# A change to a kernel

A Trainium2 kernel in raw Bass. Each change is traced through the code before it is run; then its result is given, and at the end why.

## The inputs

From the reference program:

~~~python
kernel_name = 'mk_perceiver_d1_seqx_r2_8462a0'
~~~

The reference program's inputs, by name, type and shape:

~~~text
x: float32 [8, 64, 512]
ctx_1024: float32 [8, 1601, 512]
mask_BxS2_bk1: bool [8, 1601]
L0_xattn_Wq: float32 [512, 512]
L0_xattn_bq: float32 [512]
L0_xattn_Wk: float32 [512, 512]
L0_xattn_bk: float32 [512]
L0_xattn_Wv: float32 [512, 512]
L0_xattn_bv: float32 [512]
L0_xattn_Wo: float32 [512, 512]
L0_xattn_bo: float32 [512]
L0_attn_Wq: float32 [512, 512]
L0_attn_Wk: float32 [512, 512]
L0_attn_Wv: float32 [512, 512]
L0_attn_Wo: float32 [512, 512]
L0_attn_gate_w: float32 [32]
L0_ffn_weight: float32 [512, 512]
L0_ffn_aux_weight1: float32 [512, 512]
L0_ffn_aux_weight2: float32 [512, 512]
L0_ffn_bias: float32 [512]
~~~

## The kernel

This version passes the check below. Parts that the changes do not touch are left out, as marked.

~~~python
from contextlib import ExitStack
import concourse.bass as bass
import numpy as np
from concourse import mybir
F32 = mybir.dt.float32
F32R = mybir.dt.float32r
BF16 = mybir.dt.bfloat16
F16 = mybir.dt.float16
U8 = mybir.dt.uint8
ALU = mybir.AluOpType
ACT = mybir.ActivationFunctionType
AX = mybir.AxisListType
P = 128
B, LQ, D = 8, 64, 512
S2, S2P = 1601, 1602
H, HD = 16, 32
KC = D // P
T = B * LQ
M = T // P
EPS = 1e-5
# ... lines 21 to 23 left out
NT = -(-S2 // P)
ROWS = [min(P, S2 - P * t) for t in range(NT)]
CHUNK_END = [3, 6, 9, 13]
PAIRS = 4
VRING, PTRING = 8, 3
# ... lines 29 to 34 left out
PIECES = [[], []]
# ... lines 36 to 43 left out
UNIT_PIECES = NT + 8
FIRST_PIECES = 8
SC_RING = 3
# ... lines 47 to 50 left out
def build(nc, xq, ctxT, mask, wqT, wkT, wvT, woT, bq, bk, bv, bo,
          aqT, akT, avT, aoT, gw, f1, f2, f3, fb, cosT, sinT, out):
    attn_dram = nc.dram_tensor("attn_scratch", (KC, P, B, LQ), F32).ap()
    base, loop, pro = ExitStack(), ExitStack(), ExitStack()
    def sb(ctx, name, shape, dt=F32):
        return ctx.enter_context(nc.sbuf_tensor(name, shape, dt))
    def sem(name):
        return base.enter_context(nc.semaphore(name))
    ident = sb(base, "ident", [P, P])
    gate = sb(base, "gate", [P, M])
    half_neg = sb(base, "half_neg", [P, M])
    bank = [base.enter_context(nc.psum_tensor(f"bank{i}", [P, 512], F32)) for i in range(8)]
# ... lines 63 to 81 left out
    o_fin = sb(loop, "o_fin", [64, 2, 2, P])
    o_out = sb(loop, "o_out", [P, 2, 2, LQ])
# ... lines 84 to 87 left out
    xs0 = sb(pro, "xs0", [P, M, D])
    xT0 = sb(pro, "xT0", [P, KC, T])
    w_raw = sb(pro, "w_raw", [P, KC, D])
    st0 = sb(pro, "st0", [P, M, 6])
    mv0 = sb(pro, "mv0", [P, M, 2])
    ve0 = sb(pro, "ve0", [P, M])
    rs0 = sb(pro, "rs0", [P, M])
    gate_u8 = sb(pro, "gate_u8", [P, M, S2], U8)
    q_tmp = sb(pro, "q_tmp", [P, T])
    pro.close()
    prob = sb(loop, "prob", [P, PAIRS, S2])
# ... lines 99 to 131 stand in the diff
    small_in, xq_in, wq_in, wk_in, wv_in = sem("small_in"), sem("xq_in"), sem("wq_in"), sem("wk_in"), sem("wv_in")
    raw_in = [sem(f"raw_in{k}") for k in range(KC)]
    mask_in = sem("mask_in")
    ln_stat, ln_pow, ln_done = sem("ln_stat"), sem("ln_pow"), sem("ln_done")
    pro_mm, pro_ev, q_step, q_done = sem("pro_mm"), sem("pro_ev"), sem("q_step"), sem("q_done")
    w_hi, w_lo = sem("w_hi"), sem("w_lo")
    gate_in, gate_ok = sem("gate_in"), sem("gate_ok")
    x_hi, x_lo = sem("x_hi"), sem("x_lo")
    mask_ok, bias_ok = sem("mask_ok"), sem("bias_ok")
    qbd_zero, qbd_ok = sem("qbd_zero"), sem("qbd_ok")
    pj_done, v_lo = sem("pj_done"), sem("v_lo")
    kf_ok, k_hi, k_lo = sem("kf_ok"), sem("k_hi"), sem("k_lo")
    sc_done, sc_free, nmax_ok = sem("sc_done"), sem("sc_free"), sem("nmax_ok")
    exp_ok, rinv_ok, rb_done, o_scale = sem("exp_ok"), sem("rinv_ok"), sem("rb_done"), sem("o_scale")
    v_hi = sem("v_hi")
    t_done, t_hi, t_lo = sem("t_done"), sem("t_hi"), sem("t_lo")
    pv_done = sem("pv_done")
    o_copy, o_add, o_shift, o_comb, o_ready = (sem("o_copy"), sem("o_add"), sem("o_shift"), sem("o_comb"),
                                               sem("o_ready"))
# ... lines 151 to 164 stand in the diff
            return
        eng.wait_ge(s, n)
    def wait_apart(eng, *counts):
        counts = [(sm_, n if isinstance(n, int) else eng.to_reg(n)) for sm_, n in counts]
        eng.wait_ge(ident_ok, 2)
        for sm_, n in counts:
            wait(eng, sm_, n)
    def piece_base(u):
        return u * UNIT_PIECES + FIRST_PIECES
    def batches(eng, unit):
        unit(0, 0, False)
        unit(0, 1, False)
        with eng.Fori(1, B - 1) as b:
            unit(b, 0, False)
# ... lines 179 to 191 stand in the diff
        sp.dma_start(xs0[:], xq.rearrange("(m p) d -> p m d", p=P)).then_inc(xq_in, 16)
        for dst, src in ((bq_s, bq), (bk_s, bk), (bv_s, bv)):
            sp.dma_start(dst[:], src).then_inc(small_in, 16)
        sp.dma_start(w_raw[:], wqT.rearrange("(k p) n -> p k n", p=P)).then_inc(wq_in, 16)
        def load_chunk(b, c):
            c0, n = CH[c]
            for k in range(KC):
                wait_apart(sp, (x_lo, (b * 4 + c - 1) * KC + k + 1))
                sp.dma_start(x_raw[:, k, 0:n], ctxT[b, k * P:(k + 1) * P, c0:c0 + n]).then_inc(raw_in[k], 16)
        def load_mask(b):
            wait_apart(sp, (bias_ok, b))
            sp.dma_start(mask_u8[:], mask[b].partition_broadcast(P)).then_inc(mask_in, 16)
        load_chunk(0, 0)
        load_mask(0)
        for b in range(B):
            sp.dma_start(gate_u8[64 * (b % 2):64 * (b % 2) + 64, b // 2, :], mask[b, 0:S2].partition_broadcast(64))\
                .then_inc(gate_in, 16)
        sp.wait_ge(pro_mm, M + KC)
        sp.dma_start(w_raw[:], wkT.rearrange("(k p) n -> p k n", p=P)).then_inc(wk_in, 16)
        sp.wait_ge(w_lo, 1)
        sp.dma_start(w_raw[:], wvT.rearrange("(k p) n -> p k n", p=P)).then_inc(wv_in, 16)
        for c in range(1, 4):
            load_chunk(0, c)
# ... lines 215 to 226 stand in the diff
            elif not (isinstance(b, int) and b == 0):
                wait_apart(sp, (o_ready, u))
                store(b - 1, 1)
            if h == 1 and not last:
# ... lines 231 to 251 stand in the diff
        sp.wait_ge(out_done, 16 * M)
    @block.gpsimd
    def _(pool):
        pool.memset(ident[:], 0.0).then_inc(ident_ok, 1)
        pool.wait_ge(ident_ok, 1)
        pool.affine_select(out=ident[:], in_=ident[:], compare_op=ALU.not_equal, fill=1.0, base=0,
                           pattern=[[-1, P]], channel_multiplier=1).then_inc(ident_ok, 1)
# ... lines 259 to 264 left out
        def split_chunk(b, c):
            c0, n = CH[c]
            for k in range(KC):
                pool.wait_ge(x_hi, (b * 4 + c) * KC + k + 1)
                pool.tensor_tensor(x_l[:, k, c0:c0 + n], x_raw[:, k, 0:n], x_h[:, k, c0:c0 + n].bitcast(F32),
                                   ALU.subtract).then_inc(x_lo, 1)
# ... lines 271 to 273 left out
        def make_bias(b):
            wait_apart(pool, (sc_free, b * 32), (mask_ok, b + 1))
            pool.tensor_scalar(mask_b[:], mask_f[:], -FILL, FILL, ALU.mult, ALU.add).then_inc(bias_ok, 1)
# ... lines 277 to 281 left out
        def unit(b, h, last):
            if h == 1 and not last:
                make_mask(b + 1)
                make_bias(b + 1)
                for c in range(4):
                    split_chunk(b + 1, c)
        batches(pool, unit)
        def inv_std(n):
# ... lines 290 to 304 stand in the diff
        for m in range(M):
            act.wait_ge(pro_mm, m + 1)
            act.activation(xT0[:, :, m * P:(m + 1) * P], bank[4 + m][:].rearrange("p (k t) -> p k t", k=KC), ACT.Copy)\
                .then_inc(pro_ev, 1)
        def split_chunk(b, c):
            c0, n = CH[c]
            for k in range(KC):
                act.wait_ge(raw_in[k], (b * 4 + c) * 16 + 16)
                if not (isinstance(b, int) and b == 0):
                    act.wait_ge(pj_done, piece_base(b * 2 - 1) + V_PIECE[1][CHUNK_END[c] - 1] + 1)
                act.activation(x_h[:, k, c0:c0 + n], x_raw[:, k, 0:n], ACT.Copy).then_inc(x_hi, 1)
        split_chunk(0, 0)
        act.wait_ge(wk_in, 16)
        act.activation(wk_h[:], w_raw[:], ACT.Copy).then_inc(w_hi, 1)
        act.wait_ge(wv_in, 16)
        act.activation(wv_h[:], w_raw[:], ACT.Copy).then_inc(w_hi, 1)
        for c in range(1, 4):
            split_chunk(0, c)
        def q_blocks(b, h, u):
            wait(act, sc_done, u * 16)
            for r in range(4):
                for par in range(2):
                    src = 32 * (r % 2) + 64 * par
# ... lines 328 to 357 left out
        def unit(b, h, last):
            u = b * 2 + h
            first = isinstance(b, int) and b == 0 and h == 0
            for s in range(SLOTS):
# ... lines 362 to 374 left out
                if 0 <= s - T_LAG < NT:
                    t = s - T_LAG
                    r = ROWS[t]
                    act.wait_ge(t_done, u * NT + t + 1)
                    wait(act, pv_done, u * NT + t - PTRING + 1 if t >= PTRING else (u - 1) * NT +
                         last_with(NT, t, PTRING) + 1)
                    act.activation(pt[0:r, t % PTRING, :, 0, :], bank[3 + t % SC_RING][0:r, :].rearrange("p (a q) -> p a q", a=PAIRS),
                                   ACT.Copy).then_inc(t_hi, 1)
                if s in K_SLOT[h] and not last:
# ... lines 384 to 386 left out
                    key_hi((c, j, (u + 1) * 8 + K_SEQ.index((c, j))))
                if s == 4 and not first:
                    out_copy(u - 1)
                if s == 6 and not first:
                    out_shift(u - 1)
                if s == 7 and not last:
                    if h == 0:
                        q_blocks(b, 1, u + 1)
                    else:
                        q_blocks(b + 1, 0, u + 1)
# ... lines 397 to 456 stand in the diff
        for m in range(M):
            if m == 0:
                dve.wait_ge(xq_in, 16)
            dve.bn_stats(st0[:, m, :], xs0[:, m, :]).then_inc(ln_stat, 1)
            dve.wait_ge(ln_stat, 3 * m + 1)
            dve.bn_aggr(mv0[:, m, :], st0[:, m, :]).then_inc(ln_stat, 1)
            dve.wait_ge(ln_stat, 3 * m + 2)
            dve.tensor_scalar(ve0[:, m:m + 1], mv0[:, m, 1:2], EPS, None, ALU.add).then_inc(ln_stat, 1)
        for m in range(M):
            dve.wait_ge(ln_pow, m + 2)
            dve.tensor_scalar(xs0[:, m, :], xs0[:, m, :], mv0[:, m, 0:1], rs0[:, m:m + 1],
                              ALU.subtract, ALU.mult).then_inc(ln_done, 1)
        dve.wait_ge(small_in, 48)
        for g in range(KC):
            dve.wait_ge(pro_mm, M + g + 1)
            dve.tensor_scalar(q_tmp[:], bank[g][:], bq_s[:, g:g + 1], XSCALE, ALU.add, ALU.mult).then_inc(q_step, 1)
# ... lines 473 to 475 left out
            dve.tensor_tensor(qT[:, 1, g, :], q_tmp[:], qT[:, 0, g, :].bitcast(F32), ALU.subtract).then_inc(q_done, 1)
            dve.wait_ge(q_done, g + 1)
        dve.wait_ge(gate_in, 16 * B)
        dve.tensor_reduce(gate[:], gate_u8[:], AX.X, ALU.max).then_inc(gate_ok, 1)
        dve.wait_ge(w_hi, 1)
        dve.tensor_tensor(wk_l[:], w_raw[:], wk_h[:].bitcast(F32), ALU.subtract).then_inc(w_lo, 1)
# ... lines 482 to 504 left out
        def score_chunk(u, p, c):
            if p == 0 and c == 0:
                wait(dve, t_done, u * NT)
# ... lines 508 to 510 left out
            dve.tensor_tensor_reduce(prob[:, p, c0:c0 + n], bank[3 + (4 * p + c) % SC_RING][:, 0:n], mask_b[:, c0:c0 + n],
                                     1.0, -3.0e38, ALU.add, ALU.max, smax[:, p, c:c + 1]).then_inc(sc_free, 1)
        def neg_max(u, p):
            dve.wait_ge(sc_free, u * 16 + 4 * p + 4)
            dve.tensor_reduce(nmax[:, p:p + 1], smax[:, p, :], AX.X, ALU.max, negate=True).then_inc(nmax_ok, 1)
        def recip(u, h, p):
# ... lines 517 to 519 left out
            dve.reciprocal(rinv[:, h, p:p + 1], rsum[:, p:p + 1]).then_inc(rinv_ok, 1)
        def out_add(u):
            for j in range(2):
                dve.wait_ge(o_copy, u * 2 + j + 1)
                dve.tensor_tensor(o_sb[:, j, :, 0, :], o_sb[:, j, :, 0, :], o_sb[:, j, :, 1, :], ALU.add).then_inc(o_add, 1)
            dve.wait_ge(o_add, (u + 1) * 2)
# ... lines 526 to 532 stand in the diff
            wait(dve, o_stored[h], b * 16)
            for a in range(2):
                for i in range(2):
# ... lines 536 to 542 stand in the diff
            dve.wait_ge(v_hi, u * NT + s + 1)
            r = ROWS[s]
            pj = bank[pj_bank(s if last else V_PIECE[h][s])]
            dve.tensor_tensor(v[0:r, s % VRING, :, 1, :], pj[0:r, 0:256].rearrange("p (a d) -> p a d", a=PAIRS),
                              v[0:r, s % VRING, :, 0, :].bitcast(F32), ALU.subtract).then_inc(v_lo, 1)
        def unit(b, h, last):
            u = b * 2 + h
            first = isinstance(b, int) and b == 0 and h == 0
            key_pending = None
            for s in range(SLOTS):
                if s < 4:
# ... lines 554 to 556 left out
                    if s > 0:
                        value_lo(u, h, s - 1, last)
# ... lines 559 to 575 left out
                if s in K_SLOT[h] and not last:
                    c, j = K_SLOT[h][s]
                    nb, nh = (b, 1) if h == 0 else (b + 1, 0)
                    i = K_SEQ.index((c, j))
                    key_full(c, j, (u + 1) * 8 + i, piece_base(u) + K_PIECE[h][(c, j)], 2 * nh + j,
                             pj_bank(K_PIECE[h][(c, j)]), nb)
                    key_pending = (c, j, (u + 1) * 8 + i)
                if 0 <= s - T_LAG < NT:
                    t = s - T_LAG
                    r = ROWS[t]
                    dve.wait_ge(t_hi, u * NT + t + 1)
                    dve.tensor_tensor(pt[0:r, t % PTRING, :, 1, :], bank[3 + t % SC_RING][0:r, :].rearrange("p (a q) -> p a q", a=PAIRS),
                                      pt[0:r, t % PTRING, :, 0, :].bitcast(F32), ALU.subtract).then_inc(t_lo, 1)
# ... lines 589 to 675 stand in the diff
        for m in range(M):
            pe.wait_ge(ln_done, m + 1)
            for k in range(KC):
                t = pe.transpose(bank[4 + m][:, k * P:(k + 1) * P], xs0[:, m, k * P:(k + 1) * P], ident[:])
            t.then_inc(pro_mm, 1)
        pe.wait_ge(pro_ev, M)
        pe.wait_ge(wq_in, 16)
        for g in range(KC):
            for k in range(KC):
                q = pe.matmul(bank[g][:], w_raw[:, k, g * P:(g + 1) * P], xT0[:, k, :], start=(k == 0), stop=(k == KC - 1))
# ... lines 686 to 688 left out
        def key_piece(c, j, b, h, bk):
            c0, n = CH[c]
            g = slice((2 * h + j) * P, (2 * h + j + 1) * P)
            if h == 0 and j == 0:
                pe.wait_ge(x_lo, b * 16 + 4 * (c + 1))
# ... lines 694 to 697 left out
            mm_.then_inc(pj_done, 1)
# ... lines 699 to 702 left out
        def bank_free(u, h, i, last):
            if i < 3:
                kind, what = PIECES[1 - h][UNIT_PIECES - 3 + i]
# ... lines 706 to 711 left out
            else:
                kind, what = PIECES[h][i - 3]
# ... lines 714 to 717 left out
        def score_chunk(u, p, c):
# ... lines 719 to 727 left out
            for l in range(2):
                s_ = pe.matmul(bank[3 + i % SC_RING][:, 0:n], q_bd[:, p, 1 - l, :], ks[:, p, c0:c0 + n],
                               start=(l == 0), stop=(l == 1))
            s_.then_inc(sc_done, 1)
        def value_tile(u, h, s, last, parts=((0, 12),)):
# ... lines 733 to 745 left out
        def turn_tile(u, t):
# ... lines 747 to 753 left out
            for p in range(PAIRS):
                t_ = pe.transpose(bank[3 + t % SC_RING][0:r, p * P:(p + 1) * P], prob[:, p, t * P:t * P + r], ident[:])
            t_.then_inc(t_done, 1)
        def product_tile(u, t):
# ... lines 758 to 762 left out
            for p in range(PAIRS):
                o_ = pe.matmul(bank[6 + p // 2][:, 256 * (p % 2):256 * (p % 2) + 256], v[0:r, t % VRING, p, :, :],
# ... lines 765 to 767 left out
        def spread_scales(u, h):
            pe.wait_ge(o_copy, (u + 1) * 2)
            pe.wait_ge(rinv_ok, (u + 1) * PAIRS)
            for p in range(PAIRS):
                r_ = pe.matmul(bank[6][:, p * P:(p + 1) * P], rinv[:, h, p:p + 1].to_broadcast([P, P]), ident[:],
                               start=True, stop=True)
            r_.then_inc(rb_done, 1)
        def unit(b, h, last):
            u = b * 2 + h
            for s in range(SLOTS):
                if s < 4:
# ... lines 779 to 783 left out
                    next(value)
                    score_chunk(u, s, 3)
                    next(value)
                elif s < NT:
                    next(value_tile(u, h, s, last))
                if s in K_SLOT[h] and not last:
                    c, j = K_SLOT[h][s]
                    i = K_PIECE[h][(c, j)]
                    bank_free(u, h, i, last)
                    key_piece(c, j, b if h == 0 else b + 1, 1 - h, pj_bank(i))
                if 0 <= s - T_LAG < NT:
                    turn_tile(u, s - T_LAG)
                if 0 <= s - PV_LAG < NT:
                    product_tile(u, s - PV_LAG)
# ... lines 798 to 883 stand in the diff
           L0_xattn_Wo, L0_xattn_bo, L0_attn_Wq, L0_attn_Wk, L0_attn_Wv, L0_attn_Wo, L0_attn_gate_w, L0_ffn_weight,
           L0_ffn_aux_weight1, L0_ffn_aux_weight2, L0_ffn_bias):
    import concourse.bacc as bacc
    from concourse.bass_utils import run_bass_kernel_spmd
    def tr(a):
        return np.ascontiguousarray(np.asarray(a).T)
    def cols(a):
        return np.ascontiguousarray(np.asarray(a).reshape(KC, P).T)
    ctx = np.asarray(ctx_1024)
    ctxT = np.zeros((B, D, S2P), ctx.dtype)
    ctxT[:, :, :S2] = ctx.transpose(0, 2, 1)
    mask = np.zeros((B, S2P), bool)
    mask[:, :S2] = np.asarray(mask_BxS2_bk1)
    half = HD // 2
# ... lines 898 to 900 left out
    cosT = np.ascontiguousarray(np.tile(np.concatenate([cos, cos], 1), (P // LQ, H)))
    sinT = np.ascontiguousarray(np.tile(np.concatenate([-sin, sin], 1), (P // LQ, H)))
    arrays = {
# ... lines 904 to 909 left out
        "gw": np.ascontiguousarray(np.tile(np.asarray(L0_attn_gate_w), P // HD).reshape(P, 1)),
# ... lines 911 to 919 left out
~~~

## The check

Each version is built for the chip and then run in the instruction-level simulator with its race detector on. The run must end, and the outputs must be finite and agree with the reference within bounds. A version can fail by a data race, a semaphore race, a deadlock, NaN or inf, wrong values, a read of memory that it has not written, or a refusal by the build. The simulator fills memory that was never written with NaN and refuses most reads of bytes that still belong to an earlier tile.

## Change 1, to the kernel above

~~~diff
--- before.py
+++ after.py
@@ -99,33 +99,45 @@
     v = sb(loop, "v", [P, VRING, PAIRS, 2, 64], F32R)
     loop.close()
     tail = ExitStack()
-    bo_s = sb(tail, "bo_s", [P, D])
-    fb_s = sb(tail, "fb_s", [P, D])
+    pads = iter(range(9))
+    def pad(nbytes):
+        return sb(tail, f"pad{next(pads)}", [P, nbytes], U8)
+    w = [None] * 8
+    w[0], w[1] = sb(tail, "w0", [P, KC, D]), sb(tail, "w1", [P, KC, D])
+    w[7] = sb(tail, "w7", [P, KC, D])
+    x1 = sb(tail, "x1", [P, M, D])
+    w[2], w[3] = sb(tail, "w2", [P, KC, D]), sb(tail, "w3", [P, KC, D])
+    aT = sb(tail, "aT", [P, KC, T])
+    pad((KC * S2P - 6 * D * 2) * 4)
+    w[4], w[5], w[6] = (sb(tail, f"w{i}", [P, KC, D]) for i in (4, 5, 6))
+    pad((KC * S2P - 6 * D * 2) * 4)
     cos_s = sb(tail, "cos_s", [P, D])
     sin_s = sb(tail, "sin_s", [P, D])
+    bo_s = sb(tail, "bo_s", [P, D])
     gw_s = sb(tail, "gw_s", [P, 1])
-    w = [sb(tail, f"w{i}", [P, KC, D]) for i in range(8)]
-    aT = sb(tail, "aT", [P, KC, T])
-    x1 = sb(tail, "x1", [P, M, D])
+    pad((KC * 450 - 3 * D - 1) * 4)
+    fb_s = sb(tail, "fb_s", [P, D])
     xn = sb(tail, "xn", [P, M, D])
     xT = sb(tail, "xT", [P, KC, T])
     st1 = sb(tail, "st1", [P, M, 6])
     mv1 = sb(tail, "mv1", [P, M, 2])
     ve1 = sb(tail, "ve1", [P, M])
     rs1 = sb(tail, "rs1", [P, M])
-    y_s = sb(tail, "y_s", [P, 2, D])
+    y_s = sb(tail, "y_s", [P, D])
     qk = sb(tail, "qk", [P, 2, D])
     v_t = sb(tail, "v_t", [P, M, D])
-    rot = sb(tail, "rot", [P, 2, D])
+    rot_s = sb(tail, "rot_s", [P, 2, D])
+    rot_c = sb(tail, "rot_c", [P, 2, D])
     feat = sb(tail, "feat", [P, 2, H, 2, HD])
     featT = sb(tail, "featT", [P, 2, 8, P])
+    causal = sb(tail, "causal", [P, LQ])
+    ones = sb(tail, "ones", [P, HD])
     sc = sb(tail, "sc", [P, H, LQ])
     mx = sb(tail, "mx", [P, H])
-    sm = sb(tail, "sm", [P, H])
-    ri = sb(tail, "ri", [P, H])
     pb = sb(tail, "pb", [P, H, P])
     pbT = sb(tail, "pbT", [P, H, P])
     o_t = sb(tail, "o_t", [P, KC, P])
+    o_r = sb(tail, "o_r", [P, KC, P])
     o_q = sb(tail, "o_q", [P, KC, P])
     tail.close()
     ident_ok = sem("ident_ok")
@@ -151,14 +163,14 @@
     o_stored = [sem("o_stored0"), sem("o_stored1")]
     t_in = sem("t_in")
     tw_in = [sem(f"tw_in{i}") for i in range(8)]
-    at_in = sem("at_in")
-    mm, ev = sem("mm"), sem("ev")
+    at_in, fb_in = sem("at_in"), sem("fb_in")
+    mm, ev_a, ev_v = sem("mm"), sem("ev_a"), sem("ev_v")
     t_stat, t_pow, t_norm = sem("t_stat"), sem("t_pow"), sem("t_norm")
-    rope, feat_ok = sem("rope"), sem("feat_ok")
-    caus, s_sub, s_exp, s_sum, pb_zero, pb_ok = (sem("caus"), sem("s_sub"), sem("s_exp"), sem("s_sum"),
-                                                 sem("pb_zero"), sem("pb_ok"))
-    y_bias, o_sq, a2_ok = sem("y_bias"), sem("o_sq"), sem("a2_ok")
-    res1, res2, pre_tanh, tanh_ok, res3 = (sem("res1"), sem("res2"), sem("pre_tanh"), sem("tanh_ok"), sem("res3"))
+    sin_ok, cos_ok, feat_ok = sem("sin_ok"), sem("cos_ok"), sem("feat_ok")
+    causal_ok, s_max, s_sub, s_exp, pb_zero = (sem("causal_ok"), sem("s_max"), sem("s_sub"), sem("s_exp"),
+                                               sem("pb_zero"))
+    o_step, a2_ok = sem("o_step"), sem("a2_ok")
+    res1, res2, tanh_ok, res3 = sem("res1"), sem("res2"), sem("tanh_ok"), sem("res3")
     out_done = sem("out_done")
     def wait(eng, s, n):
         if isinstance(n, int) and n <= 0:
@@ -179,13 +191,26 @@
             unit(b, 1, False)
         unit(B - 1, 0, False)
         unit(B - 1, 1, True)
-    J_Y1, J_T1, J_ATT = 0, M, 2 * M
-    J_Y2 = J_ATT + 16 * M
-    J_T2 = J_Y2 + M
-    J_F1 = J_T2 + M
-    J_F2, J_F3 = J_F1 + KC, J_F1 + 2 * KC
+    JOBS = [("y1", m, 0) for m in range(M)] + [("t1", 0, 0)] + [("qkv", 0, i) for i in range(3)] + [("t1", 1, 0)]
+    for m in range(M):
+        JOBS += [("feat", m, i) for i in range(4)] + [("score", m, i) for i in range(4)]
+        JOBS += [("qkv", m + 1, i) for i in range(3)] if m < M - 1 else [("y2", n, 0) for n in range(M - 1)]
+        JOBS += [("t1", m + 2, 0)] if m < M - 2 else []
+        JOBS += [("prob", m, i) for i in range(4)] + [("o", m, 0), ("den", m, 0)]
+    JOBS += [("y2", M - 1, 0), ("t2", 0, 0), ("t2", 1, 0), ("f1", 0, 0), ("f1", 0, 1), ("t2", 2, 0), ("t2", 3, 0),
+             ("f1", 1, 0), ("f1", 1, 1)]
+    JOBS += [("f2", hf, i) for hf in range(2) for i in range(2)] + [("f3", m, 0) for m in range(M)]
+    BY_VECTOR = ("y1", "score", "den", "y2", "f3")
     def job(kind, m, i=0):
-        return J_ATT + 16 * m + {"qkv": 0, "feat": 3, "score": 7, "prob": 11, "o": 15}[kind] + i
+        return JOBS.index((kind, m, i))
+    def bank_of(kind, m, i=0):
+        return bank[job(kind, m, i) % 8]
+    def computed(eng, kind, m, i=0):
+        eng.wait_ge(mm, job(kind, m, i) + 1)
+    def emptied(eng, kind, m, i=0):
+        n = job(kind, m, i)
+        vector = kind in BY_VECTOR
+        eng.wait_ge(ev_v if vector else ev_a, sum((j[0] in BY_VECTOR) == vector for j in JOBS[:n + 1]))
     block = base.enter_context(nc.Block())
     @block.sync
     def _(sp):
@@ -215,12 +240,23 @@
         def store(b, h):
             sp.dma_start(attn_dram[2 * h:2 * h + 2, :, b, :].rearrange("g p q -> p g q"), o_out[:, h, :, :])\
                 .then_inc(o_stored[h], 16)
+        tail_w = (woT, aqT, akT, avT, aoT, f1, f2, f3)
+        def load_weight(i):
+            sp.dma_start(w[i][:], tail_w[i].rearrange("(k p) n -> p k n", p=P)).then_inc(tw_in[i], 16)
         def unit(b, h, last):
             u = b * 2 + h
             if h == 1 and not last:
                 load_mask(b + 1)
                 load_chunk(b + 1, 0)
                 load_chunk(b + 1, 1)
+            if last:
+                sp.wait_ge(x_lo, B * 4 * KC)
+                for dst, src in ((cos_s, cosT), (sin_s, sinT), (gw_s, gw)):
+                    sp.dma_start(dst[:], src).then_inc(t_in, 16)
+                sp.dma_start(bo_s[:], bo.partition_broadcast(P)).then_inc(t_in, 16)
+                sp.wait_ge(pj_done, piece_base(u))
+                load_weight(0)
+                load_weight(1)
             if h == 1:
                 wait_apart(sp, (o_ready, u))
                 store(b, 0)
@@ -231,21 +267,16 @@
                 load_chunk(b + 1, 2)
                 load_chunk(b + 1, 3)
         batches(sp, unit)
+        sp.wait_ge(pj_done, piece_base(2 * B - 1) + NT)
+        sp.wait_ge(o_stored[0], 16 * B)
+        sp.wait_ge(o_stored[1], 16 * (B - 1))
+        sp.dma_start(aT[:, :, 0:T - LQ], attn_dram[:, :, 0:B - 1, :].rearrange("k p b q -> p k (b q)")).then_inc(at_in, 16)
+        sp.dma_start(aT[:, 0:2, T - LQ:T], attn_dram[0:2, :, B - 1, :].rearrange("k p q -> p k q")).then_inc(at_in, 16)
+        sp.dma_start(x1[:], xq.rearrange("(m p) d -> p m d", p=P)).then_inc(t_in, 16)
+        for i in range(2, 8):
+            load_weight(i)
         sp.wait_ge(o_ready, 2 * B)
-        store(B - 1, 1)
-        sp.wait_ge(o_stored[0], 16 * B)
-        sp.wait_ge(o_stored[1], 16 * B)
-        sp.dma_start(aT[:], attn_dram.rearrange("k p b q -> p k (b q)")).then_inc(at_in, 16)
-        order = (woT, aqT, akT, avT, aoT, f1, f2, f3)
-        sp.dma_start(w[0][:], order[0].rearrange("(k p) n -> p k n", p=P)).then_inc(tw_in[0], 16)
-        sp.dma_start(x1[:], xq.rearrange("(m p) d -> p m d", p=P)).then_inc(t_in, 16)
-        sp.dma_start(bo_s[:], bo.partition_broadcast(P)).then_inc(t_in, 16)
-        sp.dma_start(fb_s[:], fb.partition_broadcast(P)).then_inc(t_in, 16)
-        sp.dma_start(cos_s[:], cosT).then_inc(t_in, 16)
-        sp.dma_start(sin_s[:], sinT).then_inc(t_in, 16)
-        sp.dma_start(gw_s[:], gw).then_inc(t_in, 16)
-        for i in range(1, 8):
-            sp.dma_start(w[i][:], order[i].rearrange("(k p) n -> p k n", p=P)).then_inc(tw_in[i], 16)
+        sp.dma_start(fb_s[:], fb.partition_broadcast(P)).then_inc(fb_in, 16)
         for m in range(M):
             sp.wait_ge(res3, m + 1)
             sp.dma_start(out[m * P:(m + 1) * P, :], x1[:, m, :]).then_inc(out_done, 16)
@@ -290,15 +321,24 @@
             for m in range(M):
                 pool.wait_ge(t_stat, n * 3 * M + 3 * m + 3)
                 pool.tensor_tensor(rs1[:, m:m + 1], ve1[:, m:m + 1], half_neg[:, m:m + 1], ALU.pow).then_inc(t_pow, 1)
-        pool.wait_ge(at_in, 16)
+        pool.wait_ge(o_ready, 2 * B)
+        pool.memset(causal[:], 0.0).then_inc(causal_ok, 1)
+        pool.memset(ones[:], 1.0).then_inc(causal_ok, 1)
+        for r in range(2):
+            pool.wait_ge(causal_ok, 2 + r)
+            pool.affine_select(out=causal[64 * r:64 * r + 64], in_=causal[64 * r:64 * r + 64], compare_op=ALU.is_ge,
+                               fill=-1e9, base=0, pattern=[[-1, LQ]], channel_multiplier=1).then_inc(causal_ok, 1)
+        pool.wait_ge(causal_ok, 4)
+        inv_std(0)
+        pool.wait_ge(t_pow, M)
         pool.memset(pb[:], 0.0).then_inc(pb_zero, 1)
-        inv_std(0)
-        for m in range(M):
-            pool.wait_ge(ev, job("score", m, 3) + 1)
-            for r in range(2):
-                pool.affine_select(out=sc[64 * r:64 * r + 64], in_=sc[64 * r:64 * r + 64], compare_op=ALU.is_ge,
-                                   fill=-1e9, base=0, pattern=[[0, H], [-1, LQ]], channel_multiplier=1)\
-                    .then_inc(caus, 1)
+        pool.wait_ge(pb_zero, 1)
+        for m in range(M):
+            for i in range(2):
+                emptied(pool, "qkv", m, i)
+                if m > 0:
+                    pool.wait_ge(feat_ok, 4 * (m - 1) + 2 * i + 1)
+                pool.tensor_tensor(rot_c[:, i, :], qk[:, i, :], cos_s[:], ALU.mult).then_inc(cos_ok, 1)
         inv_std(1)
     @block.scalar
     def _(act):
@@ -397,60 +437,54 @@
         batches(act, unit)
         out_copy(2 * B - 1)
         out_shift(2 * B - 1)
-        act.wait_ge(at_in, 16)
-        n_ev = [0]
-        def take(dst, src):
-            act.wait_ge(mm, n_ev[0] + 1)
-            i = act.activation(dst, src, ACT.Copy)
-            i.then_inc(ev, 1)
-            n_ev[0] += 1
-        def bk_of(n):
-            return bank[n % 8]
-        for m in range(M):
-            if m >= 2:
-                act.wait_ge(res1, m - 1)
-            take(y_s[:, m % 2, :], bk_of(J_Y1 + m)[:])
-        for m in range(M):
-            take(xT[:, :, m * P:(m + 1) * P], bk_of(J_T1 + m)[:].rearrange("p (k t) -> p k t", k=KC))
-        for m in range(M):
+        def take(dst, kind, m, i=0, parts=KC):
+            computed(act, kind, m, i)
+            act.activation(dst, bank_of(kind, m, i)[:].rearrange("p (k t) -> p k t", k=parts), ACT.Copy).then_inc(ev_a, 1)
+        def take_qkv(m):
             for i in range(3):
                 if i < 2 and m > 0:
-                    act.wait_ge(rope, 6 * m)
-                take(qk[:, i, :] if i < 2 else v_t[:, m, :], bk_of(job("qkv", m, i))[:])
-            for f in range(2):
-                for q4 in range(2):
-                    take(featT[:, f, 4 * q4:4 * q4 + 4, :], bk_of(job("feat", m, 2 * f + q4))[:].rearrange("p (a t) -> p a t", a=4))
-            if m > 0:
-                act.wait_ge(pb_ok, 2 * m)
+                    act.wait_ge(sin_ok, 2 * (m - 1) + i + 1)
+                    act.wait_ge(cos_ok, 2 * (m - 1) + i + 1)
+                take((qk[:, i, :] if i < 2 else v_t[:, m, :]).rearrange("p (k t) -> p k t", k=KC), "qkv", m, i)
+        def take_tokens(kind, m):
+            take(xT[:, :, m * P:(m + 1) * P], kind, m)
+        take_tokens("t1", 0)
+        take_qkv(0)
+        take_tokens("t1", 1)
+        for m in range(M):
             for i in range(4):
-                src = bk_of(job("score", m, i))[:].rearrange("p (a t) -> p a t", a=4)
-                h0 = 8 * (i % 2) + i // 2
-                act.wait_ge(mm, job("score", m, i) + 1)
-                act.activation(sc[0:64, h0:h0 + 7:2, :], src[0:64, :, 0:64], ACT.Copy)
-                act.activation(sc[64:128, h0:h0 + 7:2, :], src[64:128, :, 64:128], ACT.Copy).then_inc(ev, 1)
-                n_ev[0] += 1
-            act.wait_ge(s_sub, 2 * m + 2)
-            act.activation(sc[:], sc[:], ACT.Exp).then_inc(s_exp, 1)
+                take(featT[:, i // 2, 4 * (i % 2):4 * (i % 2) + 4, :], "feat", m, i)
+            if m == 0:
+                act.wait_ge(pb_zero, 1)
+            else:
+                computed(act, "prob", m - 1, 3)
+            for hh in range(2):
+                act.wait_ge(s_sub, 2 * m + hh + 1)
+                for r in range(2):
+                    rr, heads = slice(64 * r, 64 * r + 64), slice(8 * hh, 8 * hh + 8)
+                    act.activation(pb[rr, heads, 64 * r:64 * r + 64], sc[rr, heads, :], ACT.Exp).then_inc(s_exp, 1)
+            if m < M - 1:
+                take_qkv(m + 1)
+            if m < M - 2:
+                take_tokens("t1", m + 2)
             for i in range(4):
-                take(pbT[:, 4 * i:4 * i + 4, :], bk_of(job("prob", m, i))[:].rearrange("p (a t) -> p a t", a=4))
+                take(pbT[:, 4 * i:4 * i + 4, :], "prob", m, i)
             if m > 0:
                 act.wait_ge(a2_ok, m)
-            take(o_t[:], bk_of(job("o", m))[:].rearrange("p (k t) -> p k t", k=KC))
-        for m in range(M):
-            if m >= 2:
-                act.wait_ge(res2, m - 1)
-            take(y_s[:, m % 2, :], bk_of(J_Y2 + m)[:])
-        for m in range(M):
-            take(xT[:, :, m * P:(m + 1) * P], bk_of(J_T2 + m)[:].rearrange("p (k t) -> p k t", k=KC))
-        for g in range(KC):
-            take(aT[:, g, :], bk_of(J_F1 + g)[:])
-        act.wait_ge(mm, J_F2 + KC)
-        for g in range(KC):
-            take(xT[:, g, :], bk_of(J_F2 + g)[:])
-        for m in range(M):
-            take(xn[:, m, :], bk_of(J_F3 + m)[:])
-        for m in range(M):
-            act.wait_ge(pre_tanh, m + 1)
+            take(o_t[:], "o", m)
+        take_tokens("t2", 0)
+        take_tokens("t2", 1)
+        for hf in range(2):
+            for i in range(2):
+                take(aT[:, 2 * i:2 * i + 2, 256 * hf:256 * hf + 256], "f1", hf, i, 2)
+            if hf == 0:
+                take_tokens("t2", 2)
+                take_tokens("t2", 3)
+        for hf in range(2):
+            for i in range(2):
+                take(xT[:, 2 * i:2 * i + 2, 256 * hf:256 * hf + 256], "f2", hf, i, 2)
+        for m in range(M):
+            emptied(act, "f3", m)
             act.activation(xn[:, m, :], xn[:, m, :], ACT.Tanh).then_inc(tanh_ok, 1)
     @block.vector
     def _(dve):
@@ -526,7 +560,7 @@
             dve.wait_ge(rb_done, u + 1)
             dve.tensor_tensor(o_sb[:, :, :, 0, :], o_sb[:, :, :, 0, :],
                               bank[6][:].rearrange("p (j a q) -> p j a q", j=2, a=2), ALU.mult).then_inc(o_scale, 1)
-        def out_combine(u, b, h):
+        def out_combine(u, b, h, dst):
             dve.wait_ge(o_shift, u + 1)
             dve.tensor_tensor(o_fin[:], o_sb[0:64, :, :, 0, :], o_fin[:], ALU.add).then_inc(o_comb, 1)
             dve.wait_ge(o_comb, u + 1)
@@ -536,7 +570,7 @@
                     for j in range(2):
                         r = 64 * a + 32 * i
                         g = 2 * h + j
-                        op = dve.tensor_scalar(o_out[r:r + 32, h, j, :], o_fin[32 * i:32 * i + 32, j, a, 64 * i:64 * i + 64],
+                        op = dve.tensor_scalar(dst[r:r + 32, j, :], o_fin[32 * i:32 * i + 32, j, a, 64 * i:64 * i + 64],
                                                bv_s[32 * i:32 * i + 32, g, a:a + 1], None, ALU.add)
             op.then_inc(o_ready, 1)
         def value_lo(u, h, s, last):
@@ -589,87 +623,116 @@
                 if s == 5 and not first:
                     out_add(u - 1)
                 if s == 7 and not first:
-                    out_combine(u - 1, b - 1 if h == 0 else b, 1 - h)
+                    out_combine(u - 1, b - 1 if h == 0 else b, 1 - h, o_out[:, 1 - h])
         batches(dve, unit)
         out_add(2 * B - 1)
-        out_combine(2 * B - 1, B - 1, 1)
-        dve.wait_ge(t_in, 16 * 6)
-        def layer_norm(n):
-            for m in range(M):
-                c = n * 3 * M + 3 * m
-                dve.bn_stats(st1[:, m, :], x1[:, m, :]).then_inc(t_stat, 1)
-                dve.wait_ge(t_stat, c + 1)
-                dve.bn_aggr(mv1[:, m, :], st1[:, m, :]).then_inc(t_stat, 1)
-                dve.wait_ge(t_stat, c + 2)
-                dve.tensor_scalar(ve1[:, m:m + 1], mv1[:, m, 1:2], EPS, None, ALU.add).then_inc(t_stat, 1)
-            for m in range(M):
-                dve.wait_ge(t_pow, n * M + m + 1)
-                dve.tensor_scalar(xn[:, m, :], x1[:, m, :], mv1[:, m, 0:1], rs1[:, m:m + 1],
-                                  ALU.subtract, ALU.mult).then_inc(t_norm, 1)
-        dve.wait_ge(gate_ok, 1)
-        for m in range(M):
-            dve.wait_ge(ev, J_Y1 + m + 1)
-            dve.tensor_tensor(y_s[:, m % 2, :], y_s[:, m % 2, :], bo_s[:], ALU.add).then_inc(y_bias, 1)
-            dve.wait_ge(y_bias, m + 1)
-            dve.scalar_tensor_tensor(x1[:, m, :], y_s[:, m % 2, :], gate[:, m:m + 1], x1[:, m, :],
-                                     ALU.mult, ALU.add).then_inc(res1, 1)
+        out_combine(2 * B - 1, B - 1, 1, aT[:, 2:4, T - LQ:T])
+        def statistics(n, m):
+            c = n * 3 * M + 3 * m
+            dve.bn_stats(st1[:, m, :], x1[:, m, :]).then_inc(t_stat, 1)
+            dve.wait_ge(t_stat, c + 1)
+            dve.bn_aggr(mv1[:, m, :], st1[:, m, :]).then_inc(t_stat, 1)
+            dve.wait_ge(t_stat, c + 2)
+            dve.tensor_scalar(ve1[:, m:m + 1], mv1[:, m, 1:2], EPS, None, ALU.add).then_inc(t_stat, 1)
+        def normalise(n, m):
+            dve.wait_ge(t_pow, n * M + m + 1)
+            if n == 1:
+                computed(dve, "t1", m)
+            dve.tensor_scalar(xn[:, m, :], x1[:, m, :], mv1[:, m, 0:1], rs1[:, m:m + 1],
+                              ALU.subtract, ALU.mult).then_inc(t_norm, 1)
+        def first_residual(m):
+            computed(dve, "y1", m)
+            dve.tensor_tensor(y_s[:], bank_of("y1", m)[:], bo_s[:], ALU.add).then_inc(ev_v, 1)
+            emptied(dve, "y1", m)
+            dve.scalar_tensor_tensor(x1[:, m, :], y_s[:], gate[:, m:m + 1], x1[:, m, :], ALU.mult, ALU.add).then_inc(res1, 1)
             dve.wait_ge(res1, m + 1)
-        layer_norm(0)
-        q_scale = HD ** -0.5
-        for m in range(M):
-            for i in range(2):
-                n = 6 * m + 3 * i
-                dve.wait_ge(ev, job("qkv", m, i) + 1)
-                src = qk[:, i, :].rearrange("p (h d) -> p h d", h=H)
-                dst = rot[:, i, :].rearrange("p (h d) -> p h d", h=H)
-                sn = sin_s[:].rearrange("p (h d) -> p h d", h=H)
-                if m > 0 and i == 0:
-                    dve.wait_ge(feat_ok, 4 * m)
-                dve.tensor_tensor(dst[:, :, 0:16], src[:, :, 16:32], sn[:, :, 0:16], ALU.mult)
-                dve.tensor_tensor(dst[:, :, 16:32], src[:, :, 0:16], sn[:, :, 16:32], ALU.mult).then_inc(rope, 1)
-                dve.wait_ge(rope, n + 1)
-                dve.tensor_tensor(qk[:, i, :], qk[:, i, :], cos_s[:], ALU.mult).then_inc(rope, 1)
-                dve.wait_ge(rope, n + 2)
-                dve.tensor_tensor(rot[:, i, :], rot[:, i, :], qk[:, i, :], ALU.add).then_inc(rope, 1)
-                dve.wait_ge(rope, n + 3)
-                if m > 0:
-                    dve.wait_ge(mm, job("feat", m - 1, 3) + 1)
-                one, two = (q_scale, 0.1 * q_scale) if i == 0 else (1.0, 1.0)
-                dve.tensor_scalar(feat[:, i, :, 0, :], dst, one, None, ALU.mult).then_inc(feat_ok, 1)
-                dve.scalar_tensor_tensor(feat[:, i, :, 1, :], dst, two, dst, ALU.mult, ALU.mult).then_inc(feat_ok, 1)
-            dve.wait_ge(caus, 2 * m + 2)
-            dve.tensor_reduce(mx[:], sc[:], AX.X, ALU.max).then_inc(s_sub, 1)
-            dve.wait_ge(s_sub, 2 * m + 1)
-            dve.tensor_tensor(sc[:], sc[:], mx[:].unsqueeze(2).to_broadcast([P, H, LQ]), ALU.subtract).then_inc(s_sub, 1)
-            dve.wait_ge(s_exp, m + 1)
-            dve.tensor_reduce(sm[:], sc[:], AX.X, ALU.add).then_inc(s_sum, 1)
-            dve.wait_ge(s_sum, 2 * m + 1)
-            dve.reciprocal(ri[:], sm[:]).then_inc(s_sum, 1)
-            dve.wait_ge(s_sum, 2 * m + 2)
-            if m == 0:
-                dve.wait_ge(pb_zero, 1)
-            else:
-                dve.wait_ge(mm, job("prob", m - 1, 3) + 1)
-            for r in range(2):
-                rr = slice(64 * r, 64 * r + 64)
-                dve.tensor_tensor(pb[rr, :, 64 * r:64 * r + 64], sc[rr], ri[rr].unsqueeze(2).to_broadcast([64, H, LQ]),
-                                  ALU.mult).then_inc(pb_ok, 1)
-            dve.wait_ge(ev, job("o", m) + 1)
-            dve.scalar_tensor_tensor(o_q[:], o_t[:], gw_s[:, 0:1], o_t[:], ALU.mult, ALU.mult).then_inc(o_sq, 1)
-            dve.wait_ge(o_sq, m + 1)
+            statistics(0, m)
+        def second_residual(m):
+            computed(dve, "y2", m)
+            dve.tensor_tensor(x1[:, m, :], x1[:, m, :], bank_of("y2", m)[:], ALU.add).then_inc(ev_v, 1)
+            emptied(dve, "y2", m)
+            statistics(1, m)
+        def rotate(m, i):
+            n = 2 * m + i
+            emptied(dve, "qkv", m, i)
+            src = qk[:, i, :].rearrange("p (h d) -> p h d", h=H)
+            dst = rot_s[:, i, :].rearrange("p (h d) -> p h d", h=H)
+            cs = rot_c[:, i, :].rearrange("p (h d) -> p h d", h=H)
+            sn = sin_s[:].rearrange("p (h d) -> p h d", h=H)
+            dve.tensor_tensor(dst[:, :, 0:16], src[:, :, 16:32], sn[:, :, 0:16], ALU.mult)
+            dve.tensor_tensor(dst[:, :, 16:32], src[:, :, 0:16], sn[:, :, 16:32], ALU.mult).then_inc(sin_ok, 1)
+            if m > 0:
+                computed(dve, "feat", m - 1, 3)
+            dve.wait_ge(sin_ok, n + 1)
+            dve.wait_ge(cos_ok, n + 1)
+            first = feat[:, i, :, 0, :]
+            dve.tensor_tensor(first, dst, cs, ALU.add).then_inc(feat_ok, 1)
+            dve.wait_ge(feat_ok, 2 * n + 1)
+            dve.scalar_tensor_tensor(feat[:, i, :, 1, :], first, 0.1 if i == 0 else 1.0, first, ALU.mult, ALU.mult)\
+                .then_inc(feat_ok, 1)
+        def scores_less_max(m):
+            for hh in range(2):
+                for i in (2 * hh, 2 * hh + 1):
+                    src = bank_of("score", m, i)[:].rearrange("p (a t) -> p a t", a=4)
+                    h0 = 8 * hh + i % 2
+                    computed(dve, "score", m, i)
+                    if m > 0 and i == 0:
+                        dve.wait_ge(s_exp, 4 * m)
+                    for r in range(2):
+                        rr = slice(64 * r, 64 * r + 64)
+                        e = dve.scalar_tensor_tensor(sc[rr, h0:h0 + 7:2, :], src[rr, :, 64 * r:64 * r + 64], HD ** -0.5,
+                                                     causal[rr].unsqueeze(1).to_broadcast([64, 4, LQ]), ALU.mult, ALU.add)
+                    e.then_inc(ev_v, 1)
+                heads = slice(8 * hh, 8 * hh + 8)
+                emptied(dve, "score", m, 2 * hh + 1)
+                dve.tensor_reduce(mx[:, heads], sc[:, heads, :], AX.X, ALU.max).then_inc(s_max, 1)
+                dve.wait_ge(s_max, 2 * m + hh + 1)
+                dve.tensor_tensor(sc[:, heads, :], sc[:, heads, :], mx[:, heads].unsqueeze(2).to_broadcast([P, 8, LQ]),
+                                  ALU.subtract).then_inc(s_sub, 1)
+        def combine_heads(m):
+            computed(dve, "den", m)
+            dve.reciprocal(o_r[:].rearrange("p k t -> p (k t)"), bank_of("den", m)[:]).then_inc(ev_v, 1)
+            emptied(dve, "den", m)
+            emptied(dve, "o", m)
+            dve.tensor_tensor(o_t[:], o_t[:], o_r[:], ALU.mult).then_inc(o_step, 1)
+            dve.wait_ge(o_step, 2 * m + 1)
+            dve.scalar_tensor_tensor(o_q[:], o_t[:], gw_s[:, 0:1], o_t[:], ALU.mult, ALU.mult).then_inc(o_step, 1)
+            dve.wait_ge(o_step, 2 * m + 2)
             dve.scalar_tensor_tensor(aT[:, :, m * P:(m + 1) * P], o_q[:], 0.05, o_t[:], ALU.mult, ALU.add)\
                 .then_inc(a2_ok, 1)
-        for m in range(M):
-            dve.wait_ge(ev, J_Y2 + m + 1)
-            dve.tensor_tensor(x1[:, m, :], x1[:, m, :], y_s[:, m % 2, :], ALU.add).then_inc(res2, 1)
-            dve.wait_ge(res2, m + 1)
-        layer_norm(1)
-        for m in range(M):
-            dve.wait_ge(ev, J_F3 + m + 1)
-            dve.tensor_tensor(xn[:, m, :], xn[:, m, :], fb_s[:], ALU.add).then_inc(pre_tanh, 1)
-        for m in range(M):
-            dve.wait_ge(tanh_ok, m + 1)
-            dve.tensor_tensor(x1[:, m, :], x1[:, m, :], xn[:, m, :], ALU.add).then_inc(res3, 1)
+        dve.wait_ge(t_in, 16 * 5)
+        dve.wait_ge(gate_ok, 1)
+        for m in range(M):
+            first_residual(m)
+            if m > 0:
+                normalise(0, m - 1)
+        normalise(0, M - 1)
+        for i in range(2):
+            rotate(0, i)
+        dve.wait_ge(causal_ok, 4)
+        for m in range(M):
+            scores_less_max(m)
+            if m < M - 1:
+                for i in range(2):
+                    rotate(m + 1, i)
+            else:
+                for n in range(M - 1):
+                    second_residual(n)
+                    if n > 0:
+                        normalise(1, n - 1)
+            combine_heads(m)
+        normalise(1, M - 2)
+        second_residual(M - 1)
+        normalise(1, M - 1)
+        dve.wait_ge(fb_in, 16)
+        for m in range(M):
+            computed(dve, "f3", m)
+            dve.tensor_tensor(xn[:, m, :], bank_of("f3", m)[:], fb_s[:], ALU.add).then_inc(ev_v, 1)
+            if m > 0:
+                dve.wait_ge(tanh_ok, m)
+                dve.tensor_tensor(x1[:, m - 1, :], x1[:, m - 1, :], xn[:, m - 1, :], ALU.add).then_inc(res3, 1)
+        dve.wait_ge(tanh_ok, M)
+        dve.tensor_tensor(x1[:, M - 1, :], x1[:, M - 1, :], xn[:, M - 1, :], ALU.add).then_inc(res3, 1)
     @block.tensor
     def _(pe):
         pe.wait_ge(ident_ok, 2)
@@ -798,86 +861,111 @@
                 if s == 5 and not (isinstance(b, int) and b == 0 and h == 0):
                     spread_scales(u - 1, 1 - h)
         batches(pe, unit)
-        spread_scales(2 * B - 1, 1)
-        n_mm = [0]
-        def begin():
-            if n_mm[0] >= 8:
-                pe.wait_ge(ev, n_mm[0] - 7)
-            return bank[n_mm[0] % 8]
-        def done(i):
-            i.then_inc(mm, 1)
-            n_mm[0] += 1
-        def rows_product(xt, wt, m):
-            bk = begin()
+        def begin(kind, m, i=0):
+            n = job(kind, m, i)
+            if n >= 8:
+                emptied(pe, *JOBS[n - 8])
+            return bank[n % 8]
+        def rows_product(xt, wt, kind, m, i=0):
+            bk = begin(kind, m, i)
             for k in range(KC):
-                i = pe.matmul(bk[:], xt[:, k, m * P:(m + 1) * P], wt[:, k, :], start=(k == 0), stop=(k == KC - 1))
-            done(i)
-        def cols_product(wt, xt, g):
-            bk = begin()
-            for k in range(KC):
-                i = pe.matmul(bk[:], wt[:, k, g * P:(g + 1) * P], xt[:, k, :], start=(k == 0), stop=(k == KC - 1))
-            done(i)
-        def turn4(src):
-            bk = begin()
+                q = pe.matmul(bk[:], xt[:, k, m * P:(m + 1) * P], wt[:, k, :], start=(k == 0), stop=(k == KC - 1))
+            q.then_inc(mm, 1)
+        def cols_product(wt, xt, kind, hf):
+            for i in range(2):
+                bk = begin(kind, hf, i)
+                for a in range(2):
+                    g = 2 * i + a
+                    for k in range(KC):
+                        q = pe.matmul(bk[:, 256 * a:256 * a + 256], wt[:, k, g * P:(g + 1) * P],
+                                      xt[:, k, 256 * hf:256 * hf + 256], start=(k == 0), stop=(k == KC - 1))
+                q.then_inc(mm, 1)
+        def turn4(src, kind, m, i=0):
+            bk = begin(kind, m, i)
+            for a in range(4):
+                t_ = pe.transpose(bk[:, a * P:(a + 1) * P], src(a), ident[:])
+            t_.then_inc(mm, 1)
+        def turn_tokens(kind, m):
+            pe.wait_ge(t_norm, m + 1 + (M if kind == "t2" else 0))
+            turn4(lambda a: xn[:, m, a * P:(a + 1) * P], kind, m)
+        def project(m):
+            emptied(pe, "t1", m)
+            for i in range(3):
+                if m == 0:
+                    pe.wait_ge(tw_in[1 + i], 16)
+                rows_product(xT, w[1 + i], "qkv", m, i)
+        def scores(m):
             for i in range(4):
-                t_ = pe.transpose(bk[:, i * P:(i + 1) * P], src(i), ident[:])
-            done(t_)
-        pe.wait_ge(o_scale, 2 * B)
-        pe.wait_ge(at_in, 16)
-        pe.wait_ge(tw_in[0], 16)
-        for m in range(M):
-            rows_product(aT, w[0], m)
-        for m in range(M):
-            pe.wait_ge(t_norm, m + 1)
-            turn4(lambda i: xn[:, m, i * P:(i + 1) * P])
-        for m in range(M):
-            pe.wait_ge(ev, J_T1 + m + 1)
-            for i in range(3):
-                pe.wait_ge(tw_in[1 + i], 16)
-                rows_product(xT, w[1 + i], m)
-            for f in range(2):
-                pe.wait_ge(feat_ok, 4 * m + 2 * f + 2)
+                f, q4 = i // 2, i % 2
+                if q4 == 0:
+                    pe.wait_ge(feat_ok, 4 * m + 2 * f + 2)
                 flat = feat[:, f].rearrange("p h s d -> p (h s d)")
-                for q4 in range(2):
-                    turn4(lambda i: flat[:, (4 * q4 + i) * P:(4 * q4 + i + 1) * P])
-            pe.wait_ge(ev, job("feat", m, 3) + 1)
+                turn4(lambda a: flat[:, (4 * q4 + a) * P:(4 * q4 + a + 1) * P], "feat", m, i)
+            emptied(pe, "feat", m, 3)
             for i in range(4):
-                bk = begin()
-                r = 64 * (i // 2)
+                bk = begin("score", m, i)
+                r = 64 * (i % 2)
                 for a in range(4):
-                    hp = 4 * (i % 2) + a
+                    hp = 4 * (i // 2) + a
                     s_ = pe.matmul(bk[:, a * P:(a + 1) * P], featT[r:r + 64, 0, hp, :], featT[r:r + 64, 1, hp, :],
                                    start=True, stop=True)
-                done(s_)
-            pe.wait_ge(pb_ok, 2 * m + 2)
+                s_.then_inc(mm, 1)
+        def attend(m):
             for i in range(4):
-                turn4(lambda a: pb[:, 4 * i + a, :])
-            pe.wait_ge(ev, job("prob", m, 3) + 1)
-            bk = begin()
-            for hd in range(H):
-                r = 32 * (hd % 4)
-                o_ = pe.matmul(bk[r:r + 32, (hd // 4) * P:(hd // 4 + 1) * P], v_t[:, m, HD * hd:HD * hd + HD], pbT[:, hd, :],
-                               start=True, stop=True)
-            done(o_)
-        pe.wait_ge(tw_in[4], 16)
-        for m in range(M):
-            pe.wait_ge(a2_ok, m + 1)
-            rows_product(aT, w[4], m)
-        for m in range(M):
-            pe.wait_ge(t_norm, M + m + 1)
-            turn4(lambda i: xn[:, m, i * P:(i + 1) * P])
-        pe.wait_ge(ev, J_T2 + M)
+                pe.wait_ge(s_exp, 4 * m + 2 * (i // 2) + 2)
+                turn4(lambda a: pb[:, 4 * i + a, :], "prob", m, i)
+            if m == 0:
+                pe.wait_ge(causal_ok, 2)
+            for kind in ("o", "den"):
+                bk = begin(kind, m)
+                for hd in range(H):
+                    if kind == "o" and hd % 4 == 0:
+                        emptied(pe, "prob", m, hd // 4)
+                    r = 32 * (hd % 4)
+                    o_ = pe.matmul(bk[r:r + 32, (hd // 4) * P:(hd // 4 + 1) * P],
+                                   v_t[:, m, HD * hd:HD * hd + HD] if kind == "o" else ones[:], pbT[:, hd, :],
+                                   start=True, stop=True)
+                o_.then_inc(mm, 1)
+        pe.wait_ge(at_in, 32)
+        pe.wait_ge(tw_in[0], 16)
+        pe.wait_ge(t_lo, 2 * B * NT)
+        for m in range(M):
+            if m == M - 1:
+                spread_scales(2 * B - 1, 1)
+                pe.wait_ge(o_ready, 2 * B)
+                pe.wait_ge(o_scale, 2 * B)
+            rows_product(aT, w[0], "y1", m)
+        turn_tokens("t1", 0)
+        project(0)
+        turn_tokens("t1", 1)
+        for m in range(M):
+            scores(m)
+            if m < M - 1:
+                project(m + 1)
+                if m < M - 2:
+                    turn_tokens("t1", m + 2)
+            else:
+                pe.wait_ge(tw_in[4], 16)
+                for n in range(M - 1):
+                    pe.wait_ge(a2_ok, n + 1)
+                    rows_product(aT, w[4], "y2", n)
+            attend(m)
+        pe.wait_ge(a2_ok, M)
+        rows_product(aT, w[4], "y2", M - 1)
         pe.wait_ge(tw_in[5], 16)
-        for g in range(KC):
-            cols_product(w[5], xT, g)
-        pe.wait_ge(ev, J_F1 + KC)
+        for hf in range(2):
+            turn_tokens("t2", 2 * hf)
+            turn_tokens("t2", 2 * hf + 1)
+            emptied(pe, "t2", 2 * hf + 1)
+            cols_product(w[5], xT, "f1", hf)
         pe.wait_ge(tw_in[6], 16)
-        for g in range(KC):
-            cols_product(w[6], aT, g)
-        pe.wait_ge(ev, J_F2 + KC)
+        for hf in range(2):
+            emptied(pe, "f1", hf, 1)
+            cols_product(w[6], aT, "f2", hf)
         pe.wait_ge(tw_in[7], 16)
         for m in range(M):
-            rows_product(xT, w[7], m)
+            emptied(pe, "f2", m // 2, 1)
+            rows_product(xT, w[7], "f3", m)
     base.close()
     return nc
 def kernel(x, ctx_1024, mask_BxS2_bk1, L0_xattn_Wq, L0_xattn_bq, L0_xattn_Wk, L0_xattn_bk, L0_xattn_Wv, L0_xattn_bv,
~~~

### Trace

1. The hunks in order.
 - Tail allocation: new order with `pad`s, `w[0..7]`, `x1`, `aT` placed early; `y_s` halves; `rot_s`, `rot_c`, `causal`, `ones`, `o_r` are new; `sm`, `ri` go.
 - Semaphores: `ev` splits into `ev_a` and `ev_v`; `fb_in`, `sin_ok`, `cos_ok`, `causal_ok`, `s_max`, `o_step` are new.
 - `JOBS` list with `bank_of`, `computed`, `emptied`.
 - sync: tail loads start inside the last unit; `aT` is loaded in two parts.
 - gpsimd: `causal`, `ones`, `pb` zero, `rot_c`. scalar: fewer copies. vector: reads PSUM directly. tensor: jobs reordered.

2. Does the `JOBS` order match the tensor queue? y1 x4 (0-3), t1,0 (4), qkv0 (5-7), t1,1 (8). For m=0: feat 9-12, score 13-16, qkv1 17-19, t1,2 20, prob 21-24, o 25, den 26. m=1: feat 27-30, score 31-34, qkv2 35-37, t1,3 38, prob 39-42, o 43, den 44. m=2: feat 45-48, score 49-52, qkv3 53-55, prob 56-59, o 60, den 61. m=3: feat 62-65, score 66-69, y2 0..2 70-72, prob 73-76, o 77, den 78. Then y2,3 79, t2,0 80, t2,1 81, f1 82-83, t2,2 84, t2,3 85, f1 86-87, f2 88-91, f3 92-95. The tensor code emits scores, project or y2, turn_tokens, attend, and the same tail. It matches.

3. Does the scalar queue drain in `ev_a` order? Its takes are t1,0; qkv0; t1,1; then feat m, qkv m+1, t1 m+2, prob m, o m; then t2,0, t2,1, f1 half 0, t2,2, t2,3, f1 half 1, f2. That is the order of the non-vector jobs. Vector: y1 x4, score m x4, y2 or nothing, den m, then y2,3 and f3. In `JOBS` the y2 0..2 come before den 3, and the vector queue runs `second_residual(n)` before `combine_heads(3)`. The counts agree.

4. Can the bank ring deadlock? Job 25 (o,0) waits on job 17 (qkv1,0), which scalar takes after Exp, needing `s_sub` of score 0, whose scores are 13-16, already issued. Job 21 waits on 13, a score. Job 17 waits on 9, a feat. Job 26 (den,0) waits on 18. Scalar's `take_qkv(1)` waits `sin_ok` and `cos_ok` of m=0, issued before. Job 20 (t1,2) needs `t_norm` 3, which vector issues before `rotate(0)`. Job 34 (score 1,3) waits on 26, den 0: vector reads it in `combine_heads(0)`, after `rotate(1)`. `rotate(1)` needs `computed feat 0,3` and qkv1 emptied: fine. Vector `combine_heads(0)` needs den 0 and o 0, both ahead of job 27. Job 27 feat1 needs `feat_ok` 6 then 8 from `rotate(1)`, earlier in vector order.
 - m=3: y2,n job 70 waits on 62 (feat 3,0), taken. It needs `a2_ok` n+1 up to 3, from `combine_heads(2)`, before `scores_less_max(3)`. Vector then runs `second_residual(0..2)` and `normalise(1,0..1)`, which need `t_pow` M+1 from Pool's `inv_std(1)`, after Pool's m=3 `rot_c`. Pool's `t_stat` wait for m=0 is 15; vector gives 3 per `statistics`. Met. Job 78 (den 3) waits on 70, met.
 - Tail: job 87 waits on 79, y2,3. `turn_tokens("t2",2)` needs `t_norm` M+3, from `normalise(1,2)` after `combine_heads(3)`; t2,3 needs y2,3. y2,3 needs `a2_ok` 4. No cycle.

5. Are the start-up waits reachable? Tensor needs `at_in` 32; sync gives 16 twice after `pj_done` piece_base(15)+13 and `o_stored`. `store(B-1, 0)` at h==1 gives `o_stored[0]` 16*8; `o_stored[1]` is stored at each h==0 unit with b>0: 7 stores, 16*7. Matches `16 * (B - 1)`. In the last unit, `load_weight(0)` follows `pj_done` >= piece_base(u). Then y1,0..2 run without waiting for the last unit's output, since those rows cover batches 0-5, all stored. y1,3 uses rows 384-511, batches 6 and 7, and waits `o_ready` 2B, so vector's write of `aT[:, 2:4, 448:512]` is ordered. It comes after sync's `aT` DMA? Regions are disjoint: the first covers columns 0:448, the second groups 0:2. The vector write itself must follow last readers of the memory under it.

6. What lies under the early tail tiles? The pads encode `KC*S2P` blocks: w0, w1, w7 occupy 3*2048 elements, then x1, w2, w3, aT. Pad size is KC*S2P - 6*D*2 = 6408-6144 = 264 elements. One block of 6408 would hold three 2048-element tiles plus 264. The list before the first pad is w0, w1, w7, x1, w2, w3, aT = 7*2048, then 264, then w4-w6, 264. The base allocation is in unprinted lines (`prob` is 4*1601 elements = 6404; the lines between 99 and 131 printed only show `v`). If the loop begins with small o tiles and others, the exact bottom is left out. Sync's guards fit: w0/w1 after `pj_done` all pieces of unit 15's predecessor (k inputs finished), the rest after `pj_done` +13, when value tiles no longer read x.

7. Who still uses `ks`, `prob`, `v` and `pt` at that time? `aT`, `x1`, and w2-w7 are loaded after `pj_done` +13 and the two `o_stored` waits, while turn tiles and products of the last unit still run on `prob` and `v`. Whether they overlap depends on omitted declarations; the designed sizes (x_h and x_l each KC*S2P, x_raw KC*450) match exactly: two 6408 blocks hold three 2048 tiles plus 264 pad each, and `cos`,`sin`,`bo`,`gw` with pad make KC*450 of `x_raw`. That leaves one group of 4: with w0, w1, w7, x1 in front, 4*2048 = 8192 elements, equal to `wk_h`, `wk_l`, `wv_h`, `wv_l` (each KC*D = 2048). So w0,w1 overlay `wk_h`,`wk_l` (dead after the last key piece: `piece_base(u)` guard fits), w7, x1 overlay `wv_h`, `wv_l` (dead after value pieces), w2, w3, aT overlay `x_h`, w4-w6 `x_l`. The fit is exact, and cos onwards over `x_raw`, dead after `x_lo` B*4*KC. `fb_s` onward follows, loaded after `o_ready` 2B.

8. Does unguarded compute write the later region too early? `y_s` is written by vector after its own `out_combine`; the tensor reads of `v` and `prob` ended before `pv_done`, on which the o copies rest. `xn` likewise. Pool waits `o_ready` 2B before `causal`, `ones`. Scalar's first write, `xT`, needs `mm` 5. All follow y1,3, ordered by `o_ready`.

9. PSUM at the start: y1,0 uses banks 0,1,2 for m=0..2 while vector may still read them? Tensor waits `t_lo` 2*B*NT for the transposes on 3-5. Banks 0-2 carry pieces: `pj_bank` is unprinted; value pieces of the last unit are read by vector's `value_lo`, issued before `t_lo` last entries, in strict FIFO, and `t_lo` completion follows. Scalar `v_hi` precedes `v_lo`. Then bank 3 for y1,3 is last read by `t_lo`; but `spread_scales` writes bank 6, job 6 (qkv 0,1) writes bank 6 after `o_scale` 2B. Bank 7's o copy precedes `o_scale`. Good.

10. Buffer reuse. `pb` is rewritten for m after `computed prob m-1,3`. `sc` is rewritten after `s_exp` 4m. `pbT` prob m is overwritten after o/den m-1 read it? Scalar's `take(pbT, prob, m)` needs `computed prob m`, later in tensor FIFO than den m-1, and matmuls complete in order. `featT` likewise. `qk` after `sin_ok` and `cos_ok`. `rot_s` at m+1 is overwritten by vector after its own `feat` add: `feat_ok` was waited. `rot_c` waits `feat_ok` 4(m-1)+2i+1. `o_t` waits `a2_ok`. `xT` t2 is overwritten by f2 half 0 while f1 half 1 has been computed earlier: ordered. f1 writes `aT` after y2,3: ordered.
 - `y_s` at m+1 follows `res1` m+1 wait. `normalise(1,m)` waits t1 m. `xn` in f3 follows t2. `v_t[m]` has its own slot; o's `emptied prob` count covers qkv m, earlier in `ev_a`.

11. Operands: causal add uses PSUM plus SBUF in one vector op, one PSUM input. `den` is 16 matmuls of `ones` [128,32] with fp32. The `rr` slices start at 64, both inputs alike. Pool touches only SBUF. Score scaling with 0.1 second feature: before, q second = 0.1*q_scale*dst²; now 0.1*first², then scaled by HD**-0.5 in the scores. Equal. Heads: `h0 = 8*hh + i%2`, stride 2, `r = 64*(i%2)`, hp = 4*(i//2)+a gives head 2*hp + i%2. Matches. Causal fill -1e9 added, diagonal kept; `exp` gives 0; row sums come from `pbT`, whose off-block zeros are harmless.

12. The riskiest access is the early load of weights and `aT` over attention buffers; `sp.wait_ge(pj_done, piece_base(2 * B - 1) + NT)` and the exact pads close it as far as the printed sizes go. The forecast is a pass, with residual doubt in the unprinted allocations.

Verdict before the run: it passes the check (chance of passing: 71 in 100).

### Result

The version passed the check.

## Why change 1 passed

A near version failed with a data race:

~~~text
RaceCondition: Serialization hazard (Pool instruction with Q7 core 4 writing SBUF partitions 64-79 then Pool instruction with Q7 core 0 writing SBUF partitions 64-79): the earlier instruction is Pool instruction #159 and engine Pool is only synchronized with Pool instructions through #158 when the current instruction issues; two Q7 cores both reading, or both writing, the same 16 SBUF partitions at the same time can corrupt data and hang the Pool engine (seen on trn2 hardware). Make the Pool engine wait for the earlier instruction's completion before it issues the current one.
Earlier instruction:
[cut]
~~~

From that version to this one:

~~~diff
--- before.py
+++ after.py
@@ -325,10 +325,13 @@
         pool.memset(causal[:], 0.0).then_inc(causal_ok, 1)
         pool.memset(ones[:], 1.0).then_inc(causal_ok, 1)
-        pool.wait_ge(causal_ok, 1)
         for r in range(2):
+            pool.wait_ge(causal_ok, 2 + r)
             pool.affine_select(out=causal[64 * r:64 * r + 64], in_=causal[64 * r:64 * r + 64], compare_op=ALU.is_ge,
                                fill=-1e9, base=0, pattern=[[-1, LQ]], channel_multiplier=1).then_inc(causal_ok, 1)
+        pool.wait_ge(causal_ok, 4)
         inv_std(0)
+        pool.wait_ge(t_pow, M)
         pool.memset(pb[:], 0.0).then_inc(pb_zero, 1)
+        pool.wait_ge(pb_zero, 1)
         for m in range(M):
             for i in range(2):
~~~

The weakest place is Pool's setup of `causal`. `memset(causal[:])` and `memset(ones[:])` start at partition 0, so core 4 writes partitions 64-79. The `affine_select` for `r = 1` starts at partition 64, so core 0 writes them. `pool.wait_ge(causal_ok, 2 + r)` holds the first select until both memsets complete and the second until the first select does. `pool.wait_ge(causal_ok, 4)` then orders the second select before `inv_std(0)`, whose writes start at 0 again.

The near version had only `pool.wait_ge(causal_ok, 1)`. Its message reports core 4, then core 0, writing partitions 64-79, with Pool synchronized only through #158. The pair's names are cut; likely #159 is the `ones` memset and the later instruction the `r = 1` select, since the one wait covers only the first memset.

The deciding rule is the message's: two Q7 cores must not both write the same 16 partitions without a wait for completion. The Trainium skill's "GPSIMD Engine Reference" supports it: consecutive Pool instructions are no barrier between cores. Which of the later waits (`t_pow`, `pb_zero`) are strictly needed is not run.

On a chip. No chip run of this version is shown, and a pass in the simulator leaves that open.

The trace in hindsight. The forecast was right, but no step examined Pool's consecutive writes; steps 8 and 11 stopped at `o_ready` and "Pool touches only SBUF". Steps 2 to 5, on job order, counts and deadlock, carried the forecast, and their numbers recount.

Step 8, "All follow y1,3", is false: `causal` and `ones` wait only for `o_ready` 2B, and the first `y_s` write waits for y1,0, not y1,3, after vector's own `out_combine`. Step 11, "`rr` slices start at 64", is false: they start at 0 and 64.

Steps 6 and 7 inferred the overlays from sizes with the declarations left out, and step 9 relied on the unprinted `pj_bank`. The pass settles, for the check, the doubts over overlays and banks.

To carry over. Where a change adds Pool instructions back to back on the same partitions with different start partitions, check that a wait on the earlier one's completion stands between each such pair, even when they write different tiles.
